# A change to a kernel

A Trainium2 kernel in Tile. Each change is traced through the code before it is run; then its result is given, and at the end why.

## The inputs

From the reference program:

~~~python
kernel_name = 'mk_hybrid_d1_jaxref_r8_64bb93'
~~~

The reference program's inputs, by name, type and shape:

~~~text
L0_attn_a_x: float32 [8, 512, 128]
L0_attn_a_Wq: float32 [128, 128]
L0_attn_a_Wk: float32 [128, 128]
L0_attn_a_Wv: float32 [128, 128]
L0_attn_a_Wb: float32 [16, 128]
L0_attn_a_Wo: float32 [128, 128]
L0_attn_a_conv_q: float32 [128, 4]
L0_attn_a_conv_k: float32 [128, 4]
L0_attn_a_conv_v: float32 [128, 4]
L0_attn_a_o_norm_w: float32 [8]
L0_attn_b_Wq: float32 [128, 128]
L0_attn_b_Wk: float32 [128, 128]
L0_attn_b_Wv: float32 [128, 128]
L0_attn_b_Wo: float32 [128, 128]
L0_attn_b_bo: float32 [128]
L0_ffn_Wg: float32 [128, 8]
L0_ffn_W1: float32 [8, 128, 256]
L0_ffn_W2: float32 [8, 256, 128]
~~~

## The kernel

This version passes the check below.

~~~python
from contextlib import ExitStack
import concourse.bass as bass
import concourse.tile as tile
from concourse import mybir
from concourse.masks import make_identity
from concourse._compat import with_exitstack
F32 = mybir.dt.float32
AF = mybir.ActivationFunctionType
ALU = mybir.AluOpType
AX = mybir.AxisListType
PSUM = bass.MemoryType.PSUM
DRAM = bass.MemoryType.DRAM
P = 128
NH = 16
HD = 8
NB = 8
CH = 128
HB = 4
NE = 8
NF = 256
V1 = HD + 1
SUB = 8
STAGGER = 6
LN_EPS = 1e-5
ATT_A_EPS = 1e-6
ATT_B_EPS = 1e-5
@with_exitstack
def kernel_body(
    ctx: ExitStack,
    tc: tile.TileContext,
    x: bass.AP,
    a_wT: bass.AP,
    a_woT: bass.AP,
    a_conv: bass.AP,
    a_onorm: bass.AP,
    b_wT: bass.AP,
    b_woT: bass.AP,
    b_bo: bass.AP,
    f_wg: bass.AP,
    f_w1: bass.AP,
    f_w2: bass.AP,
    out: bass.AP,
):
    nc = tc.nc
    B, T, D = x.shape
    NCH = T // CH
    const = ctx.enter_context(tc.tile_pool(name="const", bufs=1))
    dram = ctx.enter_context(tc.tile_pool(name="dram", bufs=2, space=DRAM))
    xp = ctx.enter_context(tc.tile_pool(name="xp", bufs=4))
    work = ctx.enter_context(tc.tile_pool(name="work", bufs=2))
    small = ctx.enter_context(tc.tile_pool(name="small", bufs=4))
    conv = ctx.enter_context(tc.tile_pool(name="conv", bufs=2))
    pair = ctx.enter_context(tc.tile_pool(name="pair", bufs=1))
    rec = ctx.enter_context(tc.tile_pool(name="rec", bufs=2))
    ffn = ctx.enter_context(tc.tile_pool(name="ffn", bufs=3))
    lin = ctx.enter_context(tc.tile_pool(name="lin", bufs=2))
    ps_tr = ctx.enter_context(tc.tile_pool(name="ps_tr", bufs=2, space=PSUM))
    ps_mm = ctx.enter_context(tc.tile_pool(name="ps_mm", bufs=2, space=PSUM))
    ps_h = ctx.enter_context(tc.tile_pool(name="ps_h", bufs=2, space=PSUM))
    ps_y = ctx.enter_context(tc.tile_pool(name="ps_y", bufs=2, space=PSUM))
    def psum_mm(name):
        return ps_mm.tile([P, 512], F32, tag="mm", name=name)
    wa = const.tile([P, 3 * D + NH], F32, name="wa")
    nc.sync.dma_start(wa, a_wT)
    cw = const.tile([P, 3, 4], F32, name="cw")
    nc.scalar.dma_start(cw, a_conv)
    woa = const.tile([P, D], F32, name="woa")
    nc.scalar.dma_start(woa, a_woT)
    onw = const.tile([P, 1], F32, name="onw")
    nc.scalar.dma_start(onw, a_onorm)
    wg = const.tile([P, NE], F32, name="wg")
    nc.scalar.dma_start(wg, f_wg)
    w1 = const.tile([P, NE, NF], F32, name="w1")
    w2 = const.tile([P, 2 * NE, D], F32, name="w2")
    wb = const.tile([P, 3 * D], F32, name="wb")
    wob = const.tile([P, D], F32, name="wob")
    bob = const.tile([P, D], F32, name="bob")
    def load_later_weights():
        nc.scalar.dma_start(w1, f_w1.rearrange("e d f -> d e f"))
        nc.scalar.dma_start(w2, f_w2.rearrange("e (c p) d -> p (e c) d", p=P))
        nc.scalar.dma_start(wb, b_wT)
        nc.scalar.dma_start(wob, b_woT)
        nc.scalar.dma_start(bob, b_bo.to_broadcast([P, D]))
    ident = const.tile([P, P], F32, name="ident")
    make_identity(nc, ident)
    woan = const.tile([P, D], F32, name="woan")
    nc.vector.tensor_scalar(woan, woa, onw, None, ALU.mult)
    tri = const.tile([P, P], F32, name="tri")
    nc.gpsimd.memset(tri, 1.0)
    nc.gpsimd.affine_select(
        out=tri, in_=tri, compare_op=ALU.is_ge, fill=0.0, base=0, pattern=[[1, P]], channel_multiplier=-1
    )
    hmask = const.tile([P, NH, V1], F32, name="hmask")
    nc.gpsimd.memset(hmask, 1.0)
    nc.gpsimd.affine_select(
        out=hmask, in_=hmask, compare_op=ALU.is_ge, fill=0.0, base=0,
        pattern=[[-HD, NH], [0, V1]], channel_multiplier=1,
    )
    nc.gpsimd.affine_select(
        out=hmask, in_=hmask, compare_op=ALU.is_ge, fill=0.0, base=HD - 1,
        pattern=[[HD, NH], [0, V1]], channel_multiplier=-1,
    )
    rank = const.tile([P, HB, NE], F32, name="rank")
    for e in range(NE):
        nc.vector.memset(rank[:, :, e : e + 1], float(NE - e))
    mhalf = const.tile([P, HB], F32, name="mhalf")
    nc.vector.memset(mhalf, -0.5)
    tail = const.tile([P, 3, NB, 3], F32, name="tail")
    nc.vector.memset(tail, 0.0)
    sbd = const.tile([P, NB, NH * V1], F32, name="sbd")
    xts = {}
    def layer_norm(xt, name):
        st = small.tile([P, HB, 6], F32, tag="st", name=f"st_{name}")
        mv = small.tile([P, HB, 2], F32, tag="mv", name=f"mv_{name}")
        for j in range(HB):
            nc.vector.bn_stats(st[:, j, :], xt[:, j, :])
            nc.vector.bn_aggr(mv[:, j, :], st[:, j, :])
        rs = small.tile([P, HB], F32, tag="rs", name=f"rs_{name}")
        nc.vector.tensor_scalar(rs, mv[:, :, 1], LN_EPS, None, ALU.add)
        nc.gpsimd.tensor_tensor(rs, rs, mhalf, ALU.pow)
        xn = work.tile([P, HB, D], F32, tag="xn", name=f"xn_{name}")
        for j in range(HB):
            nc.gpsimd.tensor_scalar(
                xn[:, j, :], xt[:, j, :], mv[:, j, 0:1], rs[:, j : j + 1], ALU.subtract, ALU.mult
            )
        return xn
    def transposed(src, pool, tag, name):
        pt = ps_tr.tile([P, HB * P], F32, tag="tr", name=f"pt_{name}")
        for j in range(HB):
            nc.tensor.transpose(pt[:, j * P : (j + 1) * P], src[:, j, :], ident)
        dst = pool.tile([P, HB * P], F32, tag=tag, name=f"{tag}_{name}")
        nc.scalar.copy(dst, pt)
        return dst
    def delta_rule(c, carry):
        scr = dram.tile([3, NB, NH * HD, CH], F32, tag="scr", name=f"scr_{c}")
        scb = dram.tile([NB, NH, CH], F32, tag="scb", name=f"scb_{c}")
        for hf in range(2):
            n = f"a{c}_{hf}"
            b0 = hf * HB
            xt = xp.tile([P, HB, D], F32, tag="x", name=f"x_{n}")
            xts[c, hf] = xt
            nc.sync.dma_start(
                xt, x[b0 : b0 + HB, c * CH : (c + 1) * CH, :].rearrange("b t d -> t b d")
            )
            yield
            xn = layer_norm(xt, n)
            yield
            xnT = transposed(xn, work, "xnT", n)
            yield
            for s in range(3):
                pp = psum_mm(f"pp_{n}_{s}")
                nc.tensor.matmul(pp, wa[:, s * D : (s + 1) * D], xnT, start=True, stop=True)
                raw = conv.tile([P, HB, CH + 3], F32, tag="raw", name=f"raw_{n}_{s}")
                tl = tail[:, s, b0 : b0 + HB, :]
                nc.vector.tensor_copy(raw[:, :, 0:3], tl)
                nc.scalar.copy(raw[:, :, 3 : CH + 3], pp.rearrange("p (b t) -> p b t", b=HB))
                if c + 1 < NCH:
                    nc.vector.tensor_copy(tl, raw[:, :, CH : CH + 3])
                y = conv.tile([P, HB, CH], F32, tag="y", name=f"y_{n}_{s}")
                nc.vector.tensor_scalar(y, raw[:, :, 0:CH], cw[:, s, 0:1], None, ALU.mult)
                for k in range(1, 4):
                    nc.vector.scalar_tensor_tensor(
                        y, raw[:, :, k : k + CH], cw[:, s, k : k + 1], y, ALU.mult, ALU.add
                    )
                ya = conv.tile([P, HB, CH], F32, tag="ya", name=f"ya_{n}_{s}")
                nc.scalar.activation(ya, y, AF.Silu)
                nc.sync.dma_start(scr[s, b0 : b0 + HB].rearrange("b c t -> c b t"), ya)
                yield
            pb = psum_mm(f"pb_{n}")
            nc.tensor.matmul(pb[:NH, :], wa[:, 3 * D :], xnT, start=True, stop=True)
            bt = conv.tile([NH, HB, CH], F32, tag="bt", name=f"bt_{n}")
            nc.scalar.activation(bt, pb[:NH, :].rearrange("p (b t) -> p b t", b=HB), AF.Sigmoid)
            nc.sync.dma_start(scb[b0 : b0 + HB].rearrange("b h t -> h b t"), bt)
            yield
        qk = pair.tile([P, 2, HD, CH], F32, tag="qk", name=f"qk_{c}")
        vv = pair.tile([P, HD, CH], F32, tag="vo", name=f"vv_{c}")
        be = pair.tile([P, CH], F32, tag="be", name=f"be_{c}")
        for s, dst in ((0, qk[:, 0]), (1, qk[:, 1]), (2, vv)):
            nc.sync.dma_start(dst, scr[s].rearrange("b (h d) t -> (b h) d t", d=HD))
        nc.sync.dma_start(be, scb.rearrange("b h t -> (b h) t"))
        yield
        sq = pair.tile([P, 2, CH, HD], F32, tag="t8", name=f"sq_{c}")
        for s in range(2):
            nc.gpsimd.tensor_tensor(sq[:, s].rearrange("p t d -> p d t"), qk[:, s], qk[:, s], ALU.mult)
        nrm = pair.tile([P, 2, CH], F32, tag="nrm", name=f"nrm_{c}")
        nc.vector.tensor_reduce(nrm, sq, AX.X, ALU.add)
        nc.vector.tensor_scalar(nrm[:, 0], nrm[:, 0], ATT_A_EPS * ATT_A_EPS, float(HD), ALU.max, ALU.mult)
        nc.vector.tensor_scalar(nrm[:, 1], nrm[:, 1], ATT_A_EPS * ATT_A_EPS, None, ALU.max)
        nc.scalar.activation(nrm, nrm, AF.Sqrt)
        nc.vector.reciprocal(nrm, nrm)
        qkn = pair.tile([P, 2, CH, HD], F32, tag="qkn", name=f"qkn_{c}")
        for s in (1, 0):
            nc.vector.tensor_tensor(
                qkn[:, s].rearrange("p t d -> p d t"), qk[:, s],
                nrm[:, s].unsqueeze(1).to_broadcast([P, HD, CH]), ALU.mult,
            )
        qn, kn = qkn[:, 0], qkn[:, 1]
        yield
        nbe = pair.tile([P, CH], F32, tag="nbe", name=f"nbe_{c}")
        nc.vector.tensor_scalar(nbe, be, -1.0, None, ALU.mult)
        W = pair.tile([P, CH, 2 * HD], F32, tag="t8", name=f"W_{c}")
        nc.vector.tensor_tensor(
            W[:, :, 0:HD], kn, nbe.unsqueeze(2).to_broadcast([P, CH, HD]), ALU.mult
        )
        nc.vector.tensor_tensor(
            W[:, :, HD:].rearrange("p t m -> p m t"), vv,
            be.unsqueeze(1).to_broadcast([P, HD, CH]), ALU.mult,
        )
        Wp = W.rearrange("p (s i) d -> p s i d", i=2)
        knp = kn.rearrange("p (s i) d -> p s i d", i=2)
        qnp = qn.rearrange("p (s i) d -> p s i d", i=2)
        NS = CH // 2
        pr = pair.tile([P, NS, HD], F32, tag="pr", name=f"pr_{c}")
        nc.vector.tensor_tensor(pr, Wp[:, :, 1, 0:HD], knp[:, :, 0, :], ALU.mult)
        kk = pair.tile([P, NS], F32, tag="kk", name=f"kk_{c}")
        nc.vector.tensor_reduce(kk, pr, AX.X, ALU.add)
        w01 = pair.tile([P, NS, 2 * HD], F32, tag="t4", name=f"w01_{c}")
        nc.vector.tensor_tensor(
            w01, Wp[:, :, 0, :], kk.unsqueeze(2).to_broadcast([P, NS, 2 * HD]), ALU.mult
        )
        nc.vector.tensor_tensor(Wp[:, :, 1, :], Wp[:, :, 1, :], w01, ALU.add)
        pq = pair.tile([P, NS, HD], F32, tag="pr", name=f"pq_{c}")
        nc.gpsimd.tensor_tensor(pq, qnp[:, :, 0, :], knp[:, :, 0, :], ALU.mult)
        qk0 = pair.tile([P, NS], F32, tag="qk0", name=f"qk0_{c}")
        nc.vector.tensor_reduce(qk0, pq, AX.X, ALU.add)
        yield
        vn = pair.tile([P, NS, 2, HD], F32, tag="vn", name=f"vn_{c}")
        o = pair.tile([P, CH, HD], F32, tag="vo", name=f"o_{c}")
        op = o.rearrange("p (s i) m -> p s i m", i=2)
        for g in range(NS // SUB):
            s0 = g * SUB
            st = rec.tile([P, SUB + 1, 3, HD, HD], F32, tag="st", name=f"st_{c}_{g}")
            pj = rec.tile([P, SUB, 2, HD, V1], F32, tag="pj", name=f"pj_{c}_{g}")
            nc.gpsimd.tensor_copy(pj[:, :, :, :, HD], Wp[:, s0 : s0 + SUB, :, HD:])
            if carry[0] is None:
                nc.vector.memset(st[:, 0, 2], 0.0)
            else:
                nc.vector.tensor_copy(st[:, 0, 2], carry[0])
            for s in range(SUB):
                S = st[:, s, 2]
                nc.vector.tensor_tensor(
                    pj[:, s, :, :, 0:HD],
                    S.unsqueeze(1).to_broadcast([P, 2, HD, HD]),
                    Wp[:, s0 + s, :, 0:HD].unsqueeze(2).to_broadcast([P, 2, HD, HD]),
                    ALU.mult,
                )
                nc.vector.tensor_reduce(vn[:, s0 + s], pj[:, s], AX.X, ALU.add)
                nc.vector.tensor_tensor(
                    st[:, s, 0:2],
                    vn[:, s0 + s].unsqueeze(3).to_broadcast([P, 2, HD, HD]),
                    knp[:, s0 + s].unsqueeze(2).to_broadcast([P, 2, HD, HD]),
                    ALU.mult,
                )
                nc.vector.tensor_reduce(
                    st[:, s + 1, 2], st[:, s].rearrange("p i m d -> p m d i"), AX.X, ALU.add
                )
                yield
            carry[0] = st[:, SUB, 2]
            for i in range(2):
                po = rec.tile([P, SUB, HD, HD], F32, tag="po", name=f"po_{c}_{g}_{i}")
                nc.gpsimd.tensor_tensor(
                    po, st[:, i : i + SUB, 2],
                    qnp[:, s0 : s0 + SUB, i, :].unsqueeze(2).to_broadcast([P, SUB, HD, HD]),
                    ALU.mult,
                )
                nc.vector.tensor_reduce(op[:, s0 : s0 + SUB, i, :], po, AX.X, ALU.add)
            yield
        oc = pair.tile([P, NS, HD], F32, tag="pr", name=f"oc_{c}")
        nc.vector.tensor_tensor(
            oc, vn[:, :, 0, :], qk0.unsqueeze(2).to_broadcast([P, NS, HD]), ALU.mult
        )
        nc.vector.tensor_tensor(op[:, :, 0, :], op[:, :, 0, :], oc, ALU.add)
        so = pair.tile([P, CH, HD], F32, tag="t4", name=f"so_{c}")
        nc.gpsimd.tensor_tensor(so, o, o, ALU.mult)
        rms = pair.tile([P, CH], F32, tag="rms", name=f"rms_{c}")
        nc.vector.tensor_reduce(rms, so, AX.X, ALU.add)
        nc.vector.tensor_scalar(rms, rms, 1.0 / HD, ATT_A_EPS, ALU.mult, ALU.add)
        nc.scalar.activation(rms, rms, AF.Sqrt)
        nc.vector.reciprocal(rms, rms)
        on = pair.tile([P, HD, CH], F32, tag="t4", name=f"on_{c}")
        nc.vector.tensor_tensor(
            on.rearrange("p m t -> p t m"), o, rms.unsqueeze(2).to_broadcast([P, CH, HD]), ALU.mult
        )
        sco = dram.tile([NB, NH * HD, CH], F32, tag="sco", name=f"sco_{c}")
        nc.sync.dma_start(sco.rearrange("b (h m) t -> (b h) m t", m=HD), on)
        oTs[c] = []
        for hf in range(2):
            oT = work.tile([P, HB, CH], F32, tag="oT", name=f"oT_{c}_{hf}", bufs=4)
            nc.sync.dma_start(oT, sco[hf * HB : (hf + 1) * HB].rearrange("b c t -> c b t"))
            oTs[c].append(oT)
        yield
    oTs = {}
    def add_projected(xt, lhsT, w, name):
        po = psum_mm(f"po_{name}")
        for j in range(HB):
            nc.tensor.matmul(po[:, j * D : (j + 1) * D], lhsT[:, j], w, start=True, stop=True)
        nc.vector.tensor_tensor(xt, xt, po.rearrange("p (b d) -> p b d", b=HB), ALU.add)
    def routed(xn, name):
        xnT = transposed(xn, work, "xnT", name)
        pl = psum_mm(f"pl_{name}")
        for j in range(HB):
            nc.tensor.matmul(
                pl[:, j * NE : (j + 1) * NE], xnT[:, j * P : (j + 1) * P], wg, start=True, stop=True
            )
        shape = [P, HB, NE]
        def tl(tag):
            return small.tile(shape, F32, tag=tag, name=f"{tag}_{name}", bufs=2)
        def row(tag):
            return small.tile([P, HB], F32, tag=tag, name=f"{tag}_{name}", bufs=2)
        def over_experts(r):
            return r.unsqueeze(2).to_broadcast(shape)
        lg = tl("lg")
        nc.vector.tensor_copy(lg, pl[:, 0 : HB * NE].rearrange("p (b e) -> p b e", b=HB))
        mx = row("mx")
        nc.vector.tensor_reduce(mx, lg, AX.X, ALU.max)
        nc.vector.tensor_tensor(lg, lg, over_experts(mx), ALU.subtract)
        p1 = tl("p1")
        nc.scalar.activation(p1, lg, AF.Exp)
        z = row("z")
        nc.vector.tensor_reduce(z, p1, AX.X, ALU.add)
        nc.vector.reciprocal(z, z)
        nc.vector.tensor_tensor(p1, p1, over_experts(z), ALU.mult)
        def first_of_largest(p, k):
            m = row(f"m{k}")
            nc.vector.tensor_reduce(m, p, AX.X, ALU.max)
            hot = tl(f"hot{k}")
            nc.vector.tensor_tensor(hot, p, over_experts(m), ALU.is_ge)
            nc.vector.tensor_tensor(hot, hot, rank, ALU.mult)
            r = row(f"r{k}")
            nc.vector.tensor_reduce(r, hot, AX.X, ALU.max)
            nc.vector.tensor_tensor(hot, hot, over_experts(r), ALU.is_equal)
            return m, hot
        m1, hot1 = first_of_largest(p1, 1)
        p2 = tl("p2")
        nc.vector.scalar_tensor_tensor(p2, hot1, -2.0, p1, ALU.mult, ALU.add)
        m2, hot2 = first_of_largest(p2, 2)
        ws = row("ws")
        nc.vector.tensor_tensor(ws, m1, m2, ALU.add)
        nc.vector.reciprocal(ws, ws)
        cb = tl("cb")
        nc.vector.tensor_tensor(hot1, hot1, over_experts(m1), ALU.mult)
        nc.vector.tensor_tensor(hot2, hot2, over_experts(m2), ALU.mult)
        nc.vector.tensor_tensor(hot1, hot1, hot2, ALU.add)
        nc.vector.tensor_tensor(cb, hot1, over_experts(ws), ALU.mult)
        return cb
    def moe(xt, name):
        xn = layer_norm(xt, name)
        yield
        cb = routed(xn, name)
        yield
        py = ps_y.tile([P, HB * P], F32, tag="y", name=f"py_{name}")
        behind = []
        def second():
            i, hT = behind.pop(0)
            nc.tensor.matmul(py, w2[:, i, :], hT, start=(i == 0), stop=(i == 2 * NE - 1))
        def scaled(e):
            xs = ffn.tile([P, HB, D], F32, tag="xs", name=f"xs_{name}_{e}")
            nc.gpsimd.tensor_tensor(
                xs, xn, cb[:, :, e : e + 1].to_broadcast([P, HB, D]), ALU.mult
            )
            return transposed(xs, ffn, "xsT", f"{name}_{e}")
        xsT = scaled(0)
        for e in range(NE):
            nxt = scaled(e + 1) if e + 1 < NE else None
            for f in range(2):
                i = 2 * e + f
                ph = ps_h.tile([P, HB * P], F32, tag="h", name=f"ph_{name}_{i}")
                nc.tensor.matmul(ph, w1[:, e, f * P : (f + 1) * P], xsT, start=True, stop=True)
                hT = ffn.tile([P, HB * P], F32, tag="hT", name=f"hT_{name}_{i}")
                nc.scalar.activation(hT, ph, AF.Relu)
                behind.append((i, hT))
                if len(behind) > 1:
                    second()
            xsT = nxt
            yield
        second()
        yT = work.tile([P, HB, P], F32, tag="yT", name=f"yT_{name}")
        nc.scalar.copy(yT, py.rearrange("p (b t) -> p b t", b=HB))
        pt = ps_tr.tile([P, HB * P], F32, tag="tr", name=f"pty_{name}")
        for j in range(HB):
            nc.tensor.transpose(pt[:, j * P : (j + 1) * P], yT[:, j, :], ident)
        nc.vector.tensor_tensor(xt, xt, pt.rearrange("p (b d) -> p b d", b=HB), ALU.add)
        yield
    def linear_attention(c, hf, xt):
        n = f"b{c}_{hf}"
        G = 4
        NG = NH // G
        xn = layer_norm(xt, n)
        yield
        xnT = transposed(xn, work, "xnT", n)
        nc.gpsimd.tensor_tensor(xt, xt, bob.unsqueeze(1).to_broadcast([P, HB, D]), ALU.add)
        att = work.tile([P, HB, D], F32, tag="att", name=f"att_{n}")
        yield
        for j in range(HB):
            b = hf * HB + j
            nj = f"{n}_{j}"
            pp = psum_mm(f"pp_{nj}")
            nc.tensor.matmul(
                pp[:, 0 : 3 * D], xnT[:, j * P : (j + 1) * P], wb, start=True, stop=True
            )
            ph = lin.tile([P, 2, D], F32, tag="ph", name=f"ph_{nj}")
            mn = lin.tile([P, 2, D], F32, tag="mn", name=f"mn_{nj}")
            p2 = pp[:, 0 : 2 * D].rearrange("p (s d) -> p s d", s=2)
            nc.vector.tensor_scalar(mn, p2, 0.0, None, ALU.min)
            nc.scalar.activation(mn, mn, AF.Exp)
            nc.vector.scalar_tensor_tensor(ph, p2, 0.0, mn, ALU.max, ALU.add)
            v1 = lin.tile([P, NH, V1], F32, tag="v1", name=f"v1_{nj}")
            nc.gpsimd.memset(v1[:, :, HD : HD + 1], 1.0)
            nc.scalar.copy(
                v1[:, :, 0:HD], pp[:, 2 * D : 3 * D].rearrange("p (h d) -> p h d", d=HD)
            )
            q = ph[:, 0].rearrange("p (h d) -> p h d", d=HD)
            k = ph[:, 1].rearrange("p (h d) -> p h d", d=HD)
            kv = lin.tile([P, NH, V1, HD], F32, tag="kv", name=f"kv_{nj}")
            nc.gpsimd.tensor_tensor(
                kv,
                k.unsqueeze(2).to_broadcast([P, NH, V1, HD]),
                v1.unsqueeze(3).to_broadcast([P, NH, V1, HD]),
                ALU.mult,
            )
            yield
            qs = lin.tile([P, NH, V1, HD], F32, tag="qs", name=f"qs_{nj}")
            for g in range(NG):
                h0 = g * G
                pc = psum_mm(f"pc_{nj}_{g}")
                w = G * V1 * HD
                nc.tensor.matmul(
                    pc[:, 0:w], tri, kv[:, h0 : h0 + G].rearrange("p h e d -> p (h e d)"),
                    start=True, stop=True,
                )
                nc.vector.tensor_tensor(
                    qs[:, h0 : h0 + G],
                    pc[:, 0:w].rearrange("p (h e d) -> p h e d", h=G, e=V1),
                    q[:, h0 : h0 + G].unsqueeze(2).to_broadcast([P, G, V1, HD]),
                    ALU.mult,
                )
            nd = lin.tile([P, NH, V1], F32, tag="nd", name=f"nd_{nj}")
            nc.vector.tensor_reduce(nd, qs, AX.X, ALU.add)
            yield
            if c > 0:
                pq = ps_tr.tile([P, HB * P], F32, tag="tr", name=f"pq_{nj}")
                nc.tensor.transpose(pq[:, 0:P], ph[:, 0], ident)
                qT = lin.tile([P, P], F32, tag="qT", name=f"qT_{nj}")
                nc.scalar.copy(qT, pq[:, 0:P])
                pS = psum_mm(f"pS_{nj}")
                nc.tensor.matmul(pS[:, 0 : NH * V1], qT, sbd[:, b, :], start=True, stop=True)
                nc.vector.tensor_tensor(
                    nd, nd, pS[:, 0 : NH * V1].rearrange("p (h e) -> p h e", e=V1), ALU.add
                )
            if c + 1 < NCH:
                pu = psum_mm(f"pu_{nj}")
                nc.tensor.matmul(
                    pu[:, 0 : NH * V1], ph[:, 1], v1.rearrange("p h e -> p (h e)"),
                    start=True, stop=True,
                )
                hm = hmask.rearrange("p h e -> p (h e)")
                if c == 0:
                    nc.vector.tensor_tensor(sbd[:, b, :], pu[:, 0 : NH * V1], hm, ALU.mult)
                else:
                    up = lin.tile([P, NH * V1], F32, tag="up", name=f"up_{nj}")
                    nc.vector.tensor_tensor(up, pu[:, 0 : NH * V1], hm, ALU.mult)
                    nc.gpsimd.tensor_tensor(sbd[:, b, :], sbd[:, b, :], up, ALU.add)
            dn = lin.tile([P, NH], F32, tag="dn", name=f"dn_{nj}")
            nc.vector.tensor_scalar(dn, nd[:, :, HD], ATT_B_EPS, None, ALU.add)
            nc.vector.reciprocal(dn, dn)
            nc.vector.tensor_tensor(
                att[:, j, :].rearrange("p (h d) -> p h d", d=HD), nd[:, :, 0:HD],
                dn.unsqueeze(2).to_broadcast([P, NH, HD]), ALU.mult,
            )
            yield
        attT = transposed(att, work, "xnT", f"att_{n}")
        add_projected(xt, attT.rearrange("p (b t) -> p b t", b=HB), wob, n)
        yield
    def after_delta_rule(c, hf):
        xt = xts[c, hf]
        add_projected(xt, oTs[c][hf], woan, f"a{c}_{hf}")
        yield
        yield from moe(xt, f"f{c}_{hf}")
        yield from linear_attention(c, hf, xt)
        yield from moe(xt, f"g{c}_{hf}")
        nc.sync.dma_start(
            out[hf * HB : (hf + 1) * HB, c * CH : (c + 1) * CH, :].rearrange("b t d -> t b d"), xt
        )
    carry = [None]
    for i, _ in enumerate(delta_rule(0, carry)):
        if i == 2:
            load_later_weights()
    for c in range(NCH):
        ahead = delta_rule(c + 1, carry) if c + 1 < NCH else iter(())
        halves = [after_delta_rule(c, 0), after_delta_rule(c, 1)]
        turn, live = 0, [True, False]
        while any(live):
            for hf in range(2):
                if live[hf]:
                    live[hf] = next(halves[hf], halves) is not halves
            for _ in range(3):
                next(ahead, None)
            turn += 1
            if turn == STAGGER:
                live[1] = True
        for _ in ahead:
            pass
_OUTS = [((8, 512, 128), "float32")]
def kernel(**inputs):
    import numpy as _np
    import concourse.bacc as _bacc
    import concourse.tile as _tile
    from concourse import mybir as _mybir
    from concourse.bass_utils import run_bass_kernel_spmd as _run
    g = {k: _np.asarray(v) for k, v in inputs.items()}
    a, b, f = "L0_attn_a_", "L0_attn_b_", "L0_ffn_"
    laid = {
        "x": g[a + "x"],
        "a_wT": _np.concatenate([g[a + n].T for n in ("Wq", "Wk", "Wv", "Wb")], axis=1),
        "a_woT": g[a + "Wo"].T,
        "a_conv": _np.concatenate([g[a + n] for n in ("conv_q", "conv_k", "conv_v")], axis=1),
        "a_onorm": _np.tile(g[a + "o_norm_w"], NH)[:, None],
        "b_wT": _np.concatenate([g[b + n].T for n in ("Wq", "Wk", "Wv")], axis=1),
        "b_woT": g[b + "Wo"].T,
        "b_bo": g[b + "bo"][None, :],
        "f_wg": g[f + "Wg"],
        "f_w1": g[f + "W1"],
        "f_w2": g[f + "W2"],
    }
    nc = _bacc.Bacc("TRN2", target_bir_lowering=False, num_devices=1)
    arrays, args = {}, []
    for name, v in laid.items():
        v = _np.ascontiguousarray(v)
        arrays[f"in_{name}_dram"] = v
        args.append(nc.dram_tensor(f"in_{name}_dram", v.shape, _mybir.dt.from_np(v.dtype), kind="ExternalInput").ap())
    for i, (shape, dtype) in enumerate(_OUTS):
        dt = _mybir.dt.from_np(_np.dtype(dtype))
        args.append(nc.dram_tensor(f"out_{i}_dram", shape, dt, kind="ExternalOutput").ap())
    with _tile.TileContext(nc) as tc:
        kernel_body(tc, *args)
    r = _run(nc, [arrays], core_ids=[0])
    return r.results[0]["out_0_dram"]
~~~

## The check

Each version is built for the chip and then run in the instruction-level simulator with its race detector on. The run must end, and the outputs must be finite and agree with the reference within bounds. A version can fail by a data race, a semaphore race, a deadlock, NaN or inf, wrong values, a read of memory that it has not written, or a refusal by the build. The simulator fills memory that was never written with NaN and refuses most reads of bytes that still belong to an earlier tile. Tile gives a tile its slot at its first write; tiles of one tag take their slots in the order in which the code first writes them, while other ready work may be reordered; a deadlock over slots is found when the kernel is built.

## Change 1, to the kernel above

~~~diff
--- before.py
+++ after.py
@@ -14,13 +14,14 @@
 NH = 16
 HD = 8
 NB = 8
-CH = 128
+CH = 64
 HB = 4
 NE = 8
 NF = 256
 V1 = HD + 1
 SUB = 8
-STAGGER = 6
+TURNS = 19
+PIECES = 47
 LN_EPS = 1e-5
 ATT_A_EPS = 1e-6
 ATT_B_EPS = 1e-5
@@ -47,7 +48,7 @@
     const = ctx.enter_context(tc.tile_pool(name="const", bufs=1))
     dram = ctx.enter_context(tc.tile_pool(name="dram", bufs=2, space=DRAM))
     xp = ctx.enter_context(tc.tile_pool(name="xp", bufs=4))
-    work = ctx.enter_context(tc.tile_pool(name="work", bufs=2))
+    work = ctx.enter_context(tc.tile_pool(name="work", bufs=3))
     small = ctx.enter_context(tc.tile_pool(name="small", bufs=4))
     conv = ctx.enter_context(tc.tile_pool(name="conv", bufs=2))
     pair = ctx.enter_context(tc.tile_pool(name="pair", bufs=1))
@@ -90,6 +91,7 @@
     nc.gpsimd.affine_select(
         out=tri, in_=tri, compare_op=ALU.is_ge, fill=0.0, base=0, pattern=[[1, P]], channel_multiplier=-1
     )
+    nc.gpsimd.memset(tri[0:CH, CH:P], 0.0)
     hmask = const.tile([P, NH, V1], F32, name="hmask")
     nc.gpsimd.memset(hmask, 1.0)
     nc.gpsimd.affine_select(
@@ -131,47 +133,46 @@
         dst = pool.tile([P, HB * P], F32, tag=tag, name=f"{tag}_{name}")
         nc.scalar.copy(dst, pt)
         return dst
+    def in_units(dram, c, i):
+        return dram[:, c * CH : (c + 1) * CH, :].rearrange("(j i) t d -> i t j d", i=2)[i]
     def delta_rule(c, carry):
         scr = dram.tile([3, NB, NH * HD, CH], F32, tag="scr", name=f"scr_{c}")
         scb = dram.tile([NB, NH, CH], F32, tag="scb", name=f"scb_{c}")
-        for hf in range(2):
-            n = f"a{c}_{hf}"
-            b0 = hf * HB
-            xt = xp.tile([P, HB, D], F32, tag="x", name=f"x_{n}")
-            xts[c, hf] = xt
-            nc.sync.dma_start(
-                xt, x[b0 : b0 + HB, c * CH : (c + 1) * CH, :].rearrange("b t d -> t b d")
-            )
+        n = f"a{c}"
+        xt = xp.tile([P, HB, D], F32, tag="x", name=f"x_{n}")
+        xts[c] = xt
+        for i in range(2):
+            nc.sync.dma_start(xt[i * CH : (i + 1) * CH], in_units(x, c, i))
+        yield
+        xn = layer_norm(xt, n)
+        yield
+        xnT = transposed(xn, work, "xnT", n)
+        yield
+        for s in range(3):
+            pp = psum_mm(f"pp_{n}_{s}")
+            nc.tensor.matmul(pp, wa[:, s * D : (s + 1) * D], xnT, start=True, stop=True)
+            raw = conv.tile([P, NB, CH + 3], F32, tag="raw", name=f"raw_{n}_{s}")
+            tl = tail[:, s]
+            nc.vector.tensor_copy(raw[:, :, 0:3], tl)
+            nc.scalar.copy(raw[:, :, 3 : CH + 3], pp.rearrange("p (b t) -> p b t", b=NB))
+            if c + 1 < NCH:
+                nc.vector.tensor_copy(tl, raw[:, :, CH : CH + 3])
+            y = conv.tile([P, NB, CH], F32, tag="y", name=f"y_{n}_{s}")
+            nc.vector.tensor_scalar(y, raw[:, :, 0:CH], cw[:, s, 0:1], None, ALU.mult)
+            for k in range(1, 4):
+                nc.vector.scalar_tensor_tensor(
+                    y, raw[:, :, k : k + CH], cw[:, s, k : k + 1], y, ALU.mult, ALU.add
+                )
+            ya = conv.tile([P, NB, CH], F32, tag="ya", name=f"ya_{n}_{s}")
+            nc.scalar.activation(ya, y, AF.Silu)
+            nc.sync.dma_start(scr[s].rearrange("b c t -> c b t"), ya)
             yield
-            xn = layer_norm(xt, n)
-            yield
-            xnT = transposed(xn, work, "xnT", n)
-            yield
-            for s in range(3):
-                pp = psum_mm(f"pp_{n}_{s}")
-                nc.tensor.matmul(pp, wa[:, s * D : (s + 1) * D], xnT, start=True, stop=True)
-                raw = conv.tile([P, HB, CH + 3], F32, tag="raw", name=f"raw_{n}_{s}")
-                tl = tail[:, s, b0 : b0 + HB, :]
-                nc.vector.tensor_copy(raw[:, :, 0:3], tl)
-                nc.scalar.copy(raw[:, :, 3 : CH + 3], pp.rearrange("p (b t) -> p b t", b=HB))
-                if c + 1 < NCH:
-                    nc.vector.tensor_copy(tl, raw[:, :, CH : CH + 3])
-                y = conv.tile([P, HB, CH], F32, tag="y", name=f"y_{n}_{s}")
-                nc.vector.tensor_scalar(y, raw[:, :, 0:CH], cw[:, s, 0:1], None, ALU.mult)
-                for k in range(1, 4):
-                    nc.vector.scalar_tensor_tensor(
-                        y, raw[:, :, k : k + CH], cw[:, s, k : k + 1], y, ALU.mult, ALU.add
-                    )
-                ya = conv.tile([P, HB, CH], F32, tag="ya", name=f"ya_{n}_{s}")
-                nc.scalar.activation(ya, y, AF.Silu)
-                nc.sync.dma_start(scr[s, b0 : b0 + HB].rearrange("b c t -> c b t"), ya)
-                yield
-            pb = psum_mm(f"pb_{n}")
-            nc.tensor.matmul(pb[:NH, :], wa[:, 3 * D :], xnT, start=True, stop=True)
-            bt = conv.tile([NH, HB, CH], F32, tag="bt", name=f"bt_{n}")
-            nc.scalar.activation(bt, pb[:NH, :].rearrange("p (b t) -> p b t", b=HB), AF.Sigmoid)
-            nc.sync.dma_start(scb[b0 : b0 + HB].rearrange("b h t -> h b t"), bt)
-            yield
+        pb = psum_mm(f"pb_{n}")
+        nc.tensor.matmul(pb[:NH, :], wa[:, 3 * D :], xnT, start=True, stop=True)
+        bt = conv.tile([NH, NB, CH], F32, tag="bt", name=f"bt_{n}")
+        nc.scalar.activation(bt, pb[:NH, :].rearrange("p (b t) -> p b t", b=NB), AF.Sigmoid)
+        nc.sync.dma_start(scb.rearrange("b h t -> h b t"), bt)
+        yield
         qk = pair.tile([P, 2, HD, CH], F32, tag="qk", name=f"qk_{c}")
         vv = pair.tile([P, HD, CH], F32, tag="vo", name=f"vv_{c}")
         be = pair.tile([P, CH], F32, tag="be", name=f"be_{c}")
@@ -283,11 +284,9 @@
         )
         sco = dram.tile([NB, NH * HD, CH], F32, tag="sco", name=f"sco_{c}")
         nc.sync.dma_start(sco.rearrange("b (h m) t -> (b h) m t", m=HD), on)
-        oTs[c] = []
-        for hf in range(2):
-            oT = work.tile([P, HB, CH], F32, tag="oT", name=f"oT_{c}_{hf}", bufs=4)
-            nc.sync.dma_start(oT, sco[hf * HB : (hf + 1) * HB].rearrange("b c t -> c b t"))
-            oTs[c].append(oT)
+        oT = work.tile([P, NB, CH], F32, tag="oT", name=f"oT_{c}")
+        nc.sync.dma_start(oT, sco.rearrange("b c t -> c b t"))
+        oTs[c] = oT.rearrange("p (j i) t -> p j (i t)", i=2)
         yield
     oTs = {}
     def add_projected(xt, lhsT, w, name):
@@ -381,8 +380,8 @@
             nc.tensor.transpose(pt[:, j * P : (j + 1) * P], yT[:, j, :], ident)
         nc.vector.tensor_tensor(xt, xt, pt.rearrange("p (b d) -> p b d", b=HB), ALU.add)
         yield
-    def linear_attention(c, hf, xt):
-        n = f"b{c}_{hf}"
+    def linear_attention(c, xt):
+        n = f"b{c}"
         G = 4
         NG = NH // G
         xn = layer_norm(xt, n)
@@ -392,7 +391,6 @@
         att = work.tile([P, HB, D], F32, tag="att", name=f"att_{n}")
         yield
         for j in range(HB):
-            b = hf * HB + j
             nj = f"{n}_{j}"
             pp = psum_mm(f"pp_{nj}")
             nc.tensor.matmul(
@@ -440,26 +438,38 @@
             if c > 0:
                 pq = ps_tr.tile([P, HB * P], F32, tag="tr", name=f"pq_{nj}")
                 nc.tensor.transpose(pq[:, 0:P], ph[:, 0], ident)
-                qT = lin.tile([P, P], F32, tag="qT", name=f"qT_{nj}")
-                nc.scalar.copy(qT, pq[:, 0:P])
+                qT = lin.tile([P, 2, P], F32, tag="qT", name=f"qT_{nj}")
+                nc.gpsimd.memset(qT[:, 0, CH:], 0.0)
+                nc.gpsimd.memset(qT[:, 1, 0:CH], 0.0)
+                for i in range(2):
+                    nc.scalar.copy(
+                        qT[:, i, i * CH : (i + 1) * CH], pq[:, i * CH : (i + 1) * CH]
+                    )
                 pS = psum_mm(f"pS_{nj}")
-                nc.tensor.matmul(pS[:, 0 : NH * V1], qT, sbd[:, b, :], start=True, stop=True)
+                for i in range(2):
+                    nc.tensor.matmul(
+                        pS[:, 0 : NH * V1], qT[:, i], sbd[:, 2 * j + i, :],
+                        start=(i == 0), stop=(i == 1),
+                    )
                 nc.vector.tensor_tensor(
                     nd, nd, pS[:, 0 : NH * V1].rearrange("p (h e) -> p h e", e=V1), ALU.add
                 )
             if c + 1 < NCH:
-                pu = psum_mm(f"pu_{nj}")
-                nc.tensor.matmul(
-                    pu[:, 0 : NH * V1], ph[:, 1], v1.rearrange("p h e -> p (h e)"),
-                    start=True, stop=True,
-                )
                 hm = hmask.rearrange("p h e -> p (h e)")
-                if c == 0:
-                    nc.vector.tensor_tensor(sbd[:, b, :], pu[:, 0 : NH * V1], hm, ALU.mult)
-                else:
-                    up = lin.tile([P, NH * V1], F32, tag="up", name=f"up_{nj}")
-                    nc.vector.tensor_tensor(up, pu[:, 0 : NH * V1], hm, ALU.mult)
-                    nc.gpsimd.tensor_tensor(sbd[:, b, :], sbd[:, b, :], up, ALU.add)
+                for i in range(2):
+                    pu = psum_mm(f"pu_{nj}_{i}")
+                    nc.tensor.matmul(
+                        pu[:, 0 : NH * V1], ph[i * CH : (i + 1) * CH, 1],
+                        v1[i * CH : (i + 1) * CH].rearrange("p h e -> p (h e)"),
+                        start=True, stop=True,
+                    )
+                    sb = sbd[:, 2 * j + i, :]
+                    if c == 0:
+                        nc.vector.tensor_tensor(sb, pu[:, 0 : NH * V1], hm, ALU.mult)
+                    else:
+                        up = lin.tile([P, NH * V1], F32, tag="up", name=f"up_{nj}_{i}")
+                        nc.vector.tensor_tensor(up, pu[:, 0 : NH * V1], hm, ALU.mult)
+                        nc.gpsimd.tensor_tensor(sb, sb, up, ALU.add)
             dn = lin.tile([P, NH], F32, tag="dn", name=f"dn_{nj}")
             nc.vector.tensor_scalar(dn, nd[:, :, HD], ATT_B_EPS, None, ALU.add)
             nc.vector.reciprocal(dn, dn)
@@ -471,34 +481,34 @@
         attT = transposed(att, work, "xnT", f"att_{n}")
         add_projected(xt, attT.rearrange("p (b t) -> p b t", b=HB), wob, n)
         yield
-    def after_delta_rule(c, hf):
-        xt = xts[c, hf]
-        add_projected(xt, oTs[c][hf], woan, f"a{c}_{hf}")
-        yield
-        yield from moe(xt, f"f{c}_{hf}")
-        yield from linear_attention(c, hf, xt)
-        yield from moe(xt, f"g{c}_{hf}")
-        nc.sync.dma_start(
-            out[hf * HB : (hf + 1) * HB, c * CH : (c + 1) * CH, :].rearrange("b t d -> t b d"), xt
-        )
+    def after_delta_rule(c):
+        xt = xts[c]
+        add_projected(xt, oTs[c], woan, f"a{c}")
+        yield
+        yield from moe(xt, f"f{c}")
+        yield from linear_attention(c, xt)
+        yield from moe(xt, f"g{c}")
+        for i in range(2):
+            nc.sync.dma_start(in_units(out, c, i), xt[i * CH : (i + 1) * CH])
     carry = [None]
     for i, _ in enumerate(delta_rule(0, carry)):
         if i == 2:
             load_later_weights()
-    for c in range(NCH):
+    live = []
+    for c in range(NCH + 1):
+        if c < NCH:
+            live.append(after_delta_rule(c))
         ahead = delta_rule(c + 1, carry) if c + 1 < NCH else iter(())
-        halves = [after_delta_rule(c, 0), after_delta_rule(c, 1)]
-        turn, live = 0, [True, False]
-        while any(live):
-            for hf in range(2):
-                if live[hf]:
-                    live[hf] = next(halves[hf], halves) is not halves
-            for _ in range(3):
+        done = 0
+        for turn in range(TURNS):
+            live = [one for one in live if next(one, live) is not live]
+            while done * TURNS < (turn + 1) * PIECES:
                 next(ahead, None)
-            turn += 1
-            if turn == STAGGER:
-                live[1] = True
+                done += 1
         for _ in ahead:
+            pass
+    for one in live:
+        for _ in one:
             pass
 _OUTS = [((8, 512, 128), "float32")]
 def kernel(**inputs):
~~~

### Trace

1. Hunks in order.
- Constants: `CH` 128→64, so `NCH`=8 and `NS`=32. `TURNS`=19 and `PIECES`=47 replace `STAGGER`.
- `work` bufs 2→3.
- New `memset(tri[0:CH, CH:P], 0.0)`.
- `in_units`; `delta_rule` handles all 8 batches in one `xt` (tag x), two DMAs by partition half; `raw` becomes [., NB, CH + 3] and `y`, `ya`, `bt` become [., NB, CH]; `tail[:, s]` is used whole.
- One `oT` [P, NB, CH], default bufs, viewed `p j (i t)`.
- `linear_attention` loses `hf` and `b`; `qT` is [P,2,P] with two memsets; `pS` is a two-matmul group; `pu` and `up` are per `i`; `sbd[:, 2*j+i]`.
- `after_delta_rule(c)`, two output DMAs, new driver loop.

2. Layout. `(j i) t d -> i t j d` gives batch b=2j+i, partition i·64+t. `xnT` column = j·128+i·64+t = b·64+t. So `pp.rearrange(b=NB)` indexes the true batch, 8×64=512 columns, one bank. `scr`, `scb` and `tail` agree with it. `oT` viewed `p j (i t)` gives `lhsT[:, j]` 128 contiguous columns i·64+t, matching the partitions of `xt[:, j]`. The output DMA uses the same view.

3. `tri`. The select keeps col−p ≥ 0. Zeroing rows 0:64, columns 64:128 removes batch i=0 keys from batch i=1 queries; rows 64+ with columns below 64 are already zero. The result is block causal. The memset follows the select on GpSimd over the same partitions, as a tracked write-after-write.

4. State terms. `qT[:,0]` has columns 0:64 copied and 64:128 zeroed; `qT[:,1]` the reverse; every byte is written. With `start=(i == 0)`, the first matmul writes all 128 partitions, columns 0:144; the second adds on set bits, as the Trainium skill's page "PSUM — Partial Sum Buffer" describes. Nothing else writes that tile between them. `sbd` for all eight batches is first written at c=0.

5. `pu` matmuls contract 64 rows, both operands starting at partition 0 or 64, output from partition 0. The Trainium skill's page "TensorE: Matmul & The Clock Gate" allows row positions 0/32/64/96 matching the operands' start. The two row tiles write separate `psum_mm` tiles, consecutive in a two-slot tag, and each is read before any reuse, so no bank has two row tiles at once. Legal.

6. Yield counts. `delta_rule`: 3+3+1+1+1+1=10, plus 4 groups×9=36, plus 1 = 47, equal to `PIECES`. At turn 18, `done` reaches 47, so `oTs[c+1]` exists before `after_delta_rule(c+1)` starts. `after_delta_rule`: 1 + moe 11 + linear attention (2+12+1=15) + moe 11 = 38; the 39th `next` issues the output DMAs. Generator c takes nexts 1–19 in round c, 20–38 in round c+1 and 39 at turn 0 of round c+2. For c=7 the final loop issues it. In each turn the older generator A=c−1 runs before B=c.

7. Piece map. Next 1 projection; 2 LN(f); 3 routed; 4–11 experts; 12 moe end; 13 LN(b); 14 `xnT`, `att`; j takes 15+3j..17+3j; 27 `attT`; 28 LN(g); 29 routed; 30–37 experts; 38 end. At turn t, B is at t+1 and A at t+20.

8. Order on `sbd`. Chunk c−1 updates j at nexts 17, 20, 23, 26; chunk c reads each one 19 turns later in program order. Correct. `carry` stays sequential because `ahead` is drained every round.

9. Tag x, 4 slots. `x_{c+1}` is written at turn 0 of round c, after generator c−2 issued its output DMAs. Live: c−1, c, c+1, plus c−2 draining. Four suffice. `oT_{c+1}` is written at turn 18 and read at the next turn 0; three suffice.

10. Tag xn, 3 slots. After turn 0 `done`=3, so LN(a) and its transpose are both in turn 0. Writes per round: a (turn 0, last read turn 0), f (turn 1, last read by `scaled(7)` in expert 6, turn 9), g (turn 8, A's expert 6 is next 36, turn 16), b (turn 12, read turn 13). At most two are live at any write. Even under strict rotation each takes the slot of the tile three back: g of previous b, b of a, a of previous f, f of previous g, all finished.

11. Tag xnT, 3 slots. B's attention `xnT` is written at turn 13 and last read by `pp` of j=3, next 24, turn 4 of the next round. Writes: turn 0 a (read by `pb`, piece 7, turn 2), turn 2 routed f, turn 7 `attT`, turn 9 routed g, turn 13. At turn 2 the attention tile, a, and routed f are live: exactly three, with `pb` traced after routed f. `attT` at turn 7 is three after the attention tile, finished at turn 4. Fits; this is what the third buffer covers.

12. Tag y, 2 banks. `py_f` lives turns 3–11; `py_g` is first written at next 30, turn 10, and read at turn 18. Two overlap at most. The next `py_f` follows the earlier one's release.

13. `lin` tags, 2 slots. A's pieces end at next 26, turn 6; B's begin at turn 14. Only one generator uses them at a time. `up` i=0,1 are consumed at once. `att` lives turn 13 to turn 7, one at a time apart from handover.

14. `ffn` tags, 3 slots. Experts overlap only at turn 10: A expert 0, B expert 7. xsT: B holds `xsT7` (written turn 9); A writes 0 and 1: three live; B's read follows A's in the same turn. At turn 11 A writes `xsT2`, with `xsT7` already read. hT: B's 13 is pending, A writes 0 and 1 (0 consumed), B writes 14 then consumes 13. Is a slot free for 14? Live are B13 and A1; A0's reader was traced earlier and needs only `py_g`, so its slot frees. B15 takes B13's; at turn 11 A2 takes B14's slot while A1 and B15 are live. This needs allocation from a free pool rather than strict rotation. The passing kernel's two staggered halves each keep a pending hT across yields with the same three slots: order A(2e+1), B even, B odd, A(2e+2), so A(2e+2) is three after its pending A(2e+1). The same situation is built there, which shows freed slots are taken. The bound here is three live.

15. `cb` (2 slots): f is written turn 2, last read turn 9; g written turn 9, read to turn 16. Fits.

16. Space. `work` gains one slot on xn, xnT, yT, att (+8 KiB), oT drops 4→3 (−2 KiB), `qT` +1 KiB. `pair` halves, saving over 20 KiB. PSUM remains 8 banks.

17. No fault was found. The tightest places are the slot counts for xnT at turn 2 and xsT/hT at turn 10, closed by `bufs=3` and the release order. The riskiest new access is the row-64 `pu` matmul, closed by `pu = psum_mm(f"pu_{nj}_{i}")` giving each row tile its own tile. The version is expected to pass.

Verdict before the run: it passes the check (chance of passing: 80 in 100).

### Result

The version passed the check. It also gave the right result on a Trainium2 chip.

## Why change 1 passed

A near version failed with a data race:

~~~text
PsumBankConflict: PSUM bank conflict (core 0): PE WRITE(pu_b0_0_987) and the earlier PE WRITE(pu_b0_0_987) both use PSUM bank 2, partitions 0-31, and nothing orders them: the earlier instruction is PE instruction #110 and engine PE is only synchronized with PE instructions through #108. PSUM collision: two Tensor Engine matmuls from different row tiles (stationary operands at SBUF partitions 0 and 64, tiling mode 64x128) write the same PSUM bank quadrant (partitions 0-127 and 0-127) without ordering. The PE array runs different row tiles of one tiling mode concurrently; on trn2 this is NRT error 1004 (PSUM_COLLISION) at 4 or more fp32 columns per matmul and silently wrong sums at 1-2 columns [cut]
~~~

From that version to this one:

~~~diff
--- before.py
+++ after.py
@@ -456,19 +456,19 @@
                 )
             if c + 1 < NCH:
-                pu = psum_mm(f"pu_{nj}")[:, 0 : 2 * NH * V1].rearrange("p (i e) -> p i e", i=2)
+                hm = hmask.rearrange("p h e -> p (h e)")
                 for i in range(2):
+                    pu = psum_mm(f"pu_{nj}_{i}")
                     nc.tensor.matmul(
-                        pu[:, i], ph[i * CH : (i + 1) * CH, 1],
+                        pu[:, 0 : NH * V1], ph[i * CH : (i + 1) * CH, 1],
                         v1[i * CH : (i + 1) * CH].rearrange("p h e -> p (h e)"),
                         start=True, stop=True,
                     )
-                hm = hmask.rearrange("p h e -> p (h e)").unsqueeze(1).to_broadcast([P, 2, NH * V1])
-                sb2 = sbd[:, 2 * j : 2 * j + 2, :]
-                if c == 0:
-                    nc.vector.tensor_tensor(sb2, pu, hm, ALU.mult)
-                else:
-                    up = lin.tile([P, 2, NH * V1], F32, tag="up", name=f"up_{nj}")
-                    nc.vector.tensor_tensor(up, pu, hm, ALU.mult)
-                    nc.gpsimd.tensor_tensor(sb2, sb2, up, ALU.add)
+                    sb = sbd[:, 2 * j + i, :]
+                    if c == 0:
+                        nc.vector.tensor_tensor(sb, pu[:, 0 : NH * V1], hm, ALU.mult)
+                    else:
+                        up = lin.tile([P, NH * V1], F32, tag="up", name=f"up_{nj}_{i}")
+                        nc.vector.tensor_tensor(up, pu[:, 0 : NH * V1], hm, ALU.mult)
+                        nc.gpsimd.tensor_tensor(sb, sb, up, ALU.add)
             dn = lin.tile([P, NH], F32, tag="dn", name=f"dn_{nj}")
             nc.vector.tensor_scalar(dn, nd[:, :, HD], ATT_B_EPS, None, ALU.add)
~~~

The exposed place is the state update in `linear_attention`. With `CH = 64`, two batches share the partitions, so the two `pu` matmuls take `ph[i * CH : (i + 1) * CH, 1]` and `v1[i * CH : (i + 1) * CH]` from partitions 0 and 64. These are different row tiles of the array.

The deciding rule is in the Trainium skill's page "PSUM — Partial Sum Buffer": different row tiles must not write one bank at once, and software must keep them apart. The message agrees with the page, including error 1004 at 4 or more columns; each matmul here writes 144.

The near version took one `psum_mm(f"pu_{nj}")` and wrote `pu[:, i]`, 2 × 144 = 288 columns of one bank. The message names that tile, `pu_b0_0_987`, twice, in bank 2, with stationary operands at partitions 0 and 64 and PE #110 unordered. Disjoint columns did not help. That version was not run on a chip.

Here `pu = psum_mm(f"pu_{nj}_{i}")` stands inside the `i` loop. Each row tile gets its own 512-column tile, a whole bank, and a bank is reused only after the VectorE read of its tile. The two `pS` matmuls share a bank but both contract all 128 partitions, so they use the same row tile.

The trace in hindsight. Step 5 decided it: it saw the row tiles at 0 and 64 and closed the risk on separate `psum_mm` tiles, the line that the near version lacks.

Step 13 is false in "`att` lives turn 13 to turn 7". The tile gets its slot at its first write, next 17, which is turn 16; the conclusion is unaffected.

Step 14 inferred free-pool allocation for `hT` from the passing kernel's staggered halves, not from a printed line. Its "This needs allocation from a free pool rather than strict rotation" is too strong: the `py` matmul that reads `hT` 13 needs nothing from `hT` 14, so under strict rotation the write of 14 would only wait for that matmul. For the same reason the passing kernel does not show "freed slots are taken". The build found no deadlock, so three slots were enough for `hT`, for `xnT` at turn 2 and for `xsT` at turn 10; it does not show which slot each tile took.

To carry over. When a change splits a matmul's contraction into partition slices that start at different rows (0 and 64), check that each such matmul writes its own PSUM tile. Disjoint columns of one bank do not separate them.
